# A change to a kernel

A Trainium2 kernel in raw Bass. Each change is traced through the code before it is run; then its result is given, and at the end why.

## The inputs

The reference program's inputs, by name, type and shape:

~~~text
x: float32 [8, 256, 512]
ctx_2048: float32 [8, 256, 512]
mask_Bx1x2048_bf1: bool [8, 1, 512]
mask_1x1xSxS2_fc1: float32 [1, 1, 256, 256]
mask_Bx1xSxS2_ff1: float32 [8, 1, 256, 256]
L0_xattn_Wq: float32 [256, 256]
L0_xattn_bq: float32 [256]
L0_xattn_Wk: float32 [256, 256]
L0_xattn_bk: float32 [256]
L0_xattn_Wv: float32 [256, 256]
L0_xattn_bv: float32 [256]
L1_xattn_ln1_s: float32 [512]
L1_xattn_ln1_b: float32 [512]
L1_xattn_w_qkv: float32 [512, 1536]
L1_xattn_b_qkv: float32 [1536]
L1_xattn_w_ao: float32 [512, 512]
L1_xattn_b_ao: float32 [512]
L1_xattn_ln2_s: float32 [512]
L1_xattn_ln2_b: float32 [512]
L1_xattn_w_q: float32 [512, 512]
L1_xattn_b_q: float32 [512]
L1_xattn_w_kv: float32 [512, 1024]
L1_xattn_b_kv: float32 [1024]
L1_xattn_w_co: float32 [512, 512]
L1_xattn_b_co: float32 [512]
L1_xattn_ln3_s: float32 [512]
L1_xattn_ln3_b: float32 [512]
L1_xattn_w1: float32 [512, 2048]
L1_xattn_b1: float32 [2048]
L1_xattn_w2: float32 [2048, 512]
L1_xattn_b2: float32 [512]
~~~

## The kernel

This version passes the check below. Parts that the changes do not touch are left out, as marked.

~~~python
from contextlib import ExitStack
import numpy as np
import concourse.bass as bass
from concourse import mybir
F32 = mybir.dt.float32
F32R = mybir.dt.float32r
U8 = mybir.dt.uint8
ALU = mybir.AluOpType
ACT = mybir.ActivationFunctionType
AX = mybir.AxisListType.X
P = 128
NB = 8
S = 256
D = 512
NH = 16
SB = S // P
DC = D // P
HG = 4
NG = NH // HG
QD = P // HG
# ... lines 21 to 27 left out
NEVER = 3.0e38
DMA = 16
NEG_LO, IS_LOW, ONE_AT, FAR_AT = range(4)
class Count:
    def __init__(self, sem, per, before=0):
        self.sem, self.per, self.before = sem, per, before
    def at(self, batch, k):
        return batch * self.per + (self.before + k)
    def wait(self, eng, batch, k):
        eng.wait_ge(self.sem, self.at(batch, k))
def every_batch(eng, body):
    body(0, True, False)
    with eng.Fori(1, NB - 1) as batch:
        body(batch, False, False)
    body(NB - 1, False, True)
class Links:
    def __init__(self, eng, sem):
        self.eng, self.sem, self.n, self.base = eng, sem, 0, 0
# ... lines 46 to 67 left out
    at = {0: [("q", 2)], 1: [("k", 2)], 2: [("q", 3)], 3: [("k", 3)], 4: [("v", 1)]}
# ... lines 69 to 73 left out
    index = {name: n for n, name in enumerate(x for step in sorted(at) for x in at[step])}
    return at, index
def layer0(nc, d, g):
    STEPS, UNITS = 32, 16
    at_full, index_full = layer0_items(False)
    at_last, index_last = layer0_items(True)
    A_ITEMS = 5
    X, ident, sel, row, moments = g["X"], g["ident"], g["sel"], g["row"], g["moments"]
    ps = g["ps"]
    SC, PT, OB, IB = 0, 4, 6, 7
    with ExitStack() as ctx:
        def sb(name, shape, dt=F32):
            return ctx.enter_context(nc.sbuf_tensor(name, shape, dt))
        def sem(name):
            return g["whole"].enter_context(nc.semaphore("l0_" + name))
# ... lines 89 to 97 left out
        raw = sb("raw", [P, 2, D])
# ... lines 99 to 130 left out
        s_score = Count(sem("score"), STEPS)
        s_max = Count(sem("max"), STEPS)
        s_exp = Count(sem("exp"), STEPS)
        s_turn = Count(sem("turn"), 2 * STEPS)
# ... lines 135 to 137 left out
        s_item = Count(sem("item"), len(index_full), A_ITEMS)
# ... lines 139 to 141 left out
        s_low = Count(sem("low"), NG)
# ... lines 143 to 153 left out
        def number_of(batch, name, n):
            if n >= 2 or (name, n) == ("v", 1):
                return batch, index_full[(name, n)] + 1
            if isinstance(batch, int) and batch == 0:
                return 0, [("q", 0), ("k", 0), ("q", 1), ("k", 1), ("v", 0)].index((name, n)) + 1 - A_ITEMS
            return batch - 1, index_full[(name, n)] + 1
        def item_at(batch, last, name, n):
            index = index_last if last else index_full
            return index[(name, n)] + 1
        wq, wk, wv = w0[:, :, 0:D], w0[:, :, D:2 * D], w0[:, :, 2 * D:2 * D + S]
        with nc.Block() as block:
            @block.sync
            def _(eng):
# ... lines 167 to 177 left out
                def batch_loads(batch, first, last):
# ... lines 179 to 182 left out
                    for G in range(NG):
# ... lines 184 to 186 left out
                        for k in range(HG):
                            head = HG * (G % 2) + k
                            for j, dst in enumerate((mean_a, second)):
                                src = out_n[QD * k + HD0 * j:QD * k + HD0 * (j + 1), G % 2, :]
# ... lines 191 to 194 left out
            def _(eng):
                def scores(batch, m):
# ... lines 197 to 200 left out
                    for a, b in ((q1, k1), (q2, k2)):
                        for i in range(2):
                            r = slice(QD * (2 * p + i), QD * (2 * p + i + 1))
                            mm = eng.matmul(ps[:, SC + 2 * p + i, :], a[r, G, P * j:P * (j + 1)], b[r, G, :],
                                            start=(a is q1), stop=(a is q2))
                    mm.then_inc(s_score.sem, 1)
                def turn(batch, m):
                    for i in range(2):
                        (s_cpv, s_cpa)[i].wait(eng, batch, m)
                        for c in range(DC):
                            mm = eng.transpose(ps[:, PT + i, P * c:P * (c + 1)], prob[:, m % 2, i, P * c:P * (c + 1)],
                                               ident[:])
                        mm.then_inc(s_turn.sem, 1)
                def pv(batch, u, first):
# ... lines 215 to 221 left out
                    for c in range(DC):
                        for k in range(HG):
                            mm = eng.matmul(ps[QD * k:QD * (k + 1), OB, P * j:P * (j + 1)], v[:, c, HG * G + k, :],
                                            probT[:, u % 2, k, c, :], start=(c == 0), stop=(c == DC - 1))
                    mm.then_inc(s_pv.sem, 1)
                def item(batch, name, n, number):
# ... lines 228 to 230 left out
                    if name in "qk":
                        w, src = (wq, x_in) if name == "q" else (wk, c_in)
                        for c in range(SB):
                            mm = eng.matmul(bank, w[:, c, P * n:P * (n + 1)], src[:, c, :], start=(c == 0), stop=(c == SB - 1))
                    elif name == "v":
                        for t in range(DC):
                            for c in range(SB):
                                mm = eng.matmul(bank[:, P * t:P * (t + 1)], c_in[:, c, P * t:P * (t + 1)],
                                                wv[:, c, P * n:P * (n + 1)], start=(c == 0), stop=(c == SB - 1))
                    elif name == "turn":
                        s_rz.wait(eng, batch, n + 1)
                        for j in range(DC):
                            mm = eng.transpose(ps[0:HG, IB, P * j:P * (j + 1)], rz[:, HG * j:HG * (j + 1)], ident[:])
                    else:
                        mm = eng.matmul(bank, sel[:], rzT[:], start=True, stop=True)
# ... lines 246 to 252 left out
                def batch_steps(batch, first, last):
                    at, index = (at_last, index_last) if last else (at_full, index_full)
                    for m in range(STEPS):
# ... lines 256 to 263 left out
                        for name, n in at.get(m, []):
                            if m == STEPS - 1 and name == "spread":
                                pv(batch, UNITS - 1, first)
                            if m == 17 and name == "q":
                                s_load.wait(eng, batch + 1, 3 * DMA)
# ... lines 269 to 271 left out
            def _(eng):
                def maxima(batch, m):
                    s_score.wait(eng, batch, m + 1)
# ... lines 275 to 296 left out
                def tile(batch, name, n, first, links):
                    if name == "q":
                        s_free.wait(eng, *number_of(batch, name, n))
                        if not first:
                            s_score.wait(eng, batch - 1, 8 * n + 8)
                        links.add(eng.tensor_copy(q_hi[:], raw[:, 0, :]))
                        eng.scalar_tensor_tensor(out=q1[:, n, :], in0=q_hi[:].bitcast(F32), scalar=row[:, NEG_LO:NEG_LO + 1],
                                                 in1=raw[:, 0, :], op0=ALU.mult, op1=ALU.add).then_inc(s_kq.sem, 1)
                    else:
                        s_free.wait(eng, *number_of(batch, name, n))
                        if not first:
                            s_score.wait(eng, batch - 1, 8 * n + 8)
                        eng.tensor_copy(k1[:, n, :], raw[:, 1, :]).then_inc(s_k1.sem, 1)
# ... lines 310 to 312 left out
                def values(batch, hf, first):
                    s_item.wait(eng, *number_of(batch, "v", hf))
                    if not first:
                        s_pv.wait(eng, batch - 1, 8 * hf + 8)
                        s_gv.wait(eng, batch - 1, hf + 1)
                    half = slice(NH // 2 * hf, NH // 2 * (hf + 1))
                    eng.tensor_tensor(v[:, :, half, 0:HD0],
                                      ps[:, IB, :].rearrange("p (c h e) -> p c h e", c=DC, e=HD0),
                                      bv0[:, P * hf:P * (hf + 1)].rearrange("p (h e) -> p h e", e=HD0)[:, None, :, :]
                                      .broadcast_to([P, DC, NH // 2, HD0]), ALU.add).then_inc(s_free.sem, 1)
                links = Links(eng, s_link)
                links.start(0)
                eng.wait_ge(s_set, 6 * DMA)
                links.add(eng.tensor_scalar(b0[:, 0, :], b0[:, 0, :], float(HD0) ** -0.5, None, ALU.mult))
                eng.memset(cnt[:], 0.0).then_inc(s_v0, 1)
                s_load.wait(eng, 0, 3 * DMA)
# ... lines 329 to 337 left out
                def batch_steps(batch, first, last, links):
                    for m in range(STEPS):
# ... lines 340 to 347 left out
                        eng.tensor_copy(probT[:, u % 2, 2 * (m % 2), :, :].rearrange("p c q -> p (c q)"),
                                        ps[:, PT, :]).then_inc(s_cpv.sem, 1)
                        if m % 8 == 7:
                            G = m // 8
                            s_exp.wait(eng, batch, m + 1)
                            if G:
                                s_item.wait(eng, batch, item_at(batch, last, "turn", G - 1))
                            elif not first:
                                s_item.wait(eng, batch - 1, index_full[("turn", NG - 1)] + 1)
                            eng.reciprocal(rz[:], z[:, G % 2, :, :].rearrange("p j h -> p (j h)")).then_inc(s_rz.sem, 1)
                        if (m % 8 == 1 and m > 1) or m == STEPS - 1:
                            G = (m - 1) // 8 if m == STEPS - 1 else m // 8 - 1
                            s_free.wait(eng, batch, item_at(batch, last, "spread", G))
                            s_pv.wait(eng, batch, 4 * G + 4)
                            if G >= 2:
                                s_re[G % 2].wait(eng, batch, 8 * DMA)
                            elif not first:
                                s_re[G % 2].wait(eng, batch - 1, 2 * 8 * DMA)
                            eng.tensor_tensor(out_n[:, G % 2, :], ps[:, OB, :], rz_wide[:], ALU.mult).then_inc(s_norm.sem, 1)
                        if m in (1, 2, 3, 4):
                            tile(batch, "qk"[(m + 1) % 2], 2 + (m - 1) // 2, first, links)
# ... lines 369 to 379 left out
                        if m == 17 and not last:
                            s_load.wait(eng, batch + 1, 3 * DMA)
# ... lines 382 to 385 left out
                            tile(batch + 1, "qk"[m % 2], (m - 18) // 2, False, links)
# ... lines 387 to 391 left out
                def finish_norm(batch, links):
                    s_fin_a.wait(eng, batch, 1)
                    links.add(eng.reciprocal(x_rstd[:], x_rstd[:]))
                    for h in range(SB):
                        ins = eng.tensor_scalar(X[:, batch, h, :], X[:, batch, h, :], x_mean[:, h:h + 1],
                                                x_rstd[:, h:h + 1], ALU.subtract, ALU.mult)
                    ins.then_inc(s_fin_v.sem, 1)
# ... lines 399 to 405 left out
                finish_variance(NB - 1)
                finish_norm(NB - 1, links)
                finish_mask(NB - 1, links)
            @block.scalar
            def _(eng):
                def probabilities(batch, m):
                    G, j, p = m // 8, m // 2 % 4, m % 2
                    s_max.wait(eng, batch, m + 1)
                    for i in range(2):
                        ins = eng.activation(prob[:, m % 2, i, :], ps[:, SC + 2 * p + i, :], ACT.Exp,
                                             bias=nmax[:, m % 4, i:i + 1],
                                             accum_out=z[:, G % 2, j, 2 * p + i:2 * p + i + 1])
                    ins.then_inc(s_exp.sem, 1)
                def take(batch, name, n, first, number):
                    s_item.wait(eng, batch, number + 1)
                    own = batch + 1 if n < 2 and name in "qkv" else batch
                    if name in "qk":
                        k = 0 if name == "q" else 1
                        if not (first and n == 0):
                            s_kq.wait(eng, own, 2 * n + k - 1)
                            s_gkq.wait(eng, own, 2 * n + k - 1)
                        eng.activation(raw[:, k, :], ps[:, IB, :], ACT.Identity, bias=b0[:, k, n:n + 1],
                                       scale=(float(HD0) ** -0.5 if k == 0 else 1.0)).then_inc(s_free.sem, 1)
                    elif name == "turn":
                        eng.activation(rzT[:], ps[0:HG, IB, :], ACT.Copy).then_inc(s_free.sem, 1)
                    elif name == "spread":
                        if not (first and n == 0):
                            s_norm.wait(eng, batch, n)
                        eng.activation(rz_wide[:], ps[:, IB, :], ACT.Copy).then_inc(s_free.sem, 1)
                eng.wait_ge(s_v0, 1)
                for n, (name, tile) in enumerate((("q", 0), ("k", 0), ("q", 1), ("k", 1))):
                    s_item.wait(eng, 0, n + 1 - A_ITEMS)
# ... lines 438 to 441 left out
                    eng.activation(raw[:, k, :], ps[:, IB, :], ACT.Identity, bias=b0[:, k, tile:tile + 1],
# ... lines 443 to 448 left out
                def batch_steps(batch, first, last):
                    at, index = (at_last, index_last) if last else (at_full, index_full)
                    for m in range(STEPS):
# ... lines 452 to 455 left out
                        elif not last:
# ... lines 457 to 460 left out
                        eng.activation(probT[:, u % 2, 2 * (m % 2) + 1, :, :].rearrange("p c q -> p (c q)"),
                                       ps[:, PT + 1, :], ACT.Copy).then_inc(s_cpa.sem, 1)
                        for name, n in at.get(m, []):
                            if name != "v":
                                take(batch, name, n, first and m < 8, index[(name, n)])
                        if not first and m == 9:
                            finish_roots(batch - 1)
                every_batch(eng, batch_steps)
                finish_roots(NB - 1)
            @block.gpsimd
            def _(eng):
                def parts(batch, name, n, first):
                    if name == "q":
                        if not first:
                            s_score.wait(eng, batch - 1, 8 * n + 8)
                        s_free.wait(eng, *number_of(batch, name, n))
                        low, one = (row[:, k:k + 1].broadcast_to([P, D]) for k in (IS_LOW, ONE_AT))
                        eng.tensor_tensor(q_low[:], raw[:, 0, :], low, ALU.mult).then_inc(s_low.sem, 1)
                        s_low.wait(eng, batch, n + 1)
                        eng.tensor_tensor(q2[:, n, :], q_low[:], one, ALU.add).then_inc(s_gkq.sem, 1)
                    else:
# ... lines 482 to 484 left out
                        eng.tensor_tensor(k_rest[:], raw[:, 1, :], k1[:, n, :].bitcast(F32), ALU.subtract)\
                           .then_inc(s_gkq.sem, 1)
                def squares(batch, hf):
                    s_free.wait(eng, *number_of(batch, "v", hf))
                    half = slice(NH // 2 * hf, NH // 2 * (hf + 1))
                    vv = v[:, :, half, 0:HD0]
                    eng.tensor_tensor(v[:, :, half, HD0:2 * HD0], vv, vv, ALU.mult).then_inc(s_gv.sem, 1)
                def finish_a(batch):
                    for by_parity in s_re:
                        by_parity.wait(eng, batch, NG // 2 * 8 * DMA)
                    eng.tensor_tensor(std_a[:], mean_a[:], mean_a[:], ALU.mult).then_inc(s_g, 1)
                    eng.wait_ge(s_g, 2 * batch + 1)
                    eng.tensor_tensor(std_a[:], second[:], std_a[:], ALU.subtract).then_inc(s_fin_g.sem, 1)
                def finish_b(batch):
                    eng.wait_ge(s_set, 6 * DMA)
# ... lines 500 to 502 left out
                    eng.wait_ge(s_set, 6 * DMA)
# ... lines 504 to 506 left out
                eng.wait_ge(s_set, 6 * DMA)
# ... lines 508 to 510 left out
                def batch_parts(batch, first, last):
                    for name, n in (("q", 2), ("k", 2), ("q", 3), ("k", 3)):
                        parts(batch, name, n, first)
                    squares(batch, 1)
                    if not first:
                        finish_a(batch - 1)
                        finish_b(batch - 1)
                    if not last:
                        for name, n in (("q", 0), ("k", 0), ("q", 1), ("k", 1)):
                            parts(batch + 1, name, n, False)
                        squares(batch + 1, 0)
                every_batch(eng, batch_parts)
# ... lines 523 to 531 stand in the diff
    return at
def attention(nc, d, g, which):
# ... lines 534 to 540 stand in the diff
    b_v, b_o = g["b_row"][:, 2 * layer, :], g["b_row"][:, 2 * layer + 1, :]
    SC, PT, OB, IB = 0, 4, 6, 7
    NM = NB if cross else 1
    SCALE = float(HD1) ** -0.5
    def items_of(first, last):
        at = {m: [x for x in names if not (first and x[0] == "out")] for m, names in layer1_items(last).items()}
# ... lines 547 to 553 stand in the diff
        def sem(name):
            return g["whole"].enter_context(nc.semaphore(f"{which}_{name}"))
        mask = sb("mask", [P, NM, SB, S])
        off = sb("off", [P, SB, S])
# ... lines 558 to 565 stand in the diff
        prob = sb("prob", [P, 2, 2, S])
        probT = sb("probT", [P, 2, HG, SB, P])
        z = sb("z", [P, 2, SB, HG])
        rz = sb("rz", [P, SB * HG])
        rzT = sb("rzT", [HG, S])
        rz_wide = sb("rz_wide", [P, S])
        heads = sb("heads", [P, NG, S])
        part = sb("part", [P, D])
        six = sb("six", [P, 6])
        two = sb("two", [P, 2])
# ... lines 576 to 578 left out
        s_ctx = Count(sem("ctx"), DMA)
        s_t = Count(sem("t"), STEPS)
        s_var = sem("var")
        s_root = sem("root")
        s_xn = Count(sem("xn"), SB)
        s_score = Count(sem("score"), STEPS)
        s_max = Count(sem("max"), STEPS)
        s_exp = Count(sem("exp"), STEPS)
        s_turn = Count(sem("turn"), STEPS)
        s_cpv = Count(sem("cpv"), STEPS // 4)
        s_cpa = Count(sem("cpa"), STEPS - STEPS // 4)
        s_pv = Count(sem("pv"), UNITS)
        s_item = Count(sem("item"), len(full_index), BEFORE - FIRST_SHORT)
# ... lines 592 to 597 stand in the diff
        LINKS, LINKS0 = 40, 10
        def index_of(first, last):
            index = items_of(first, last)[1]
            return {x: n + (FIRST_SHORT if first else 0) for x, n in index.items()}
        def number_of(batch, name, n):
            if name == "out":
# ... lines 604 to 610 stand in the diff
            if isinstance(batch, int) and batch == 0:
                return 0, ahead.index((name, n)) + 1 - (BEFORE - FIRST_SHORT)
            if isinstance(batch, int) and batch == 1:
                return 0, index_of(True, False)[(name, n)] + 1
            return batch - 1, full_index[(name, n)] + 1
# ... lines 616 to 622 stand in the diff
        with nc.Block() as block:
            @block.sync
            def _(eng):
                if cross:
                    eng.dma_start(ctxT[:], d["ctxT"][0].rearrange("(c p) s -> p c s", p=P)).then_inc(s_ctx.sem, DMA)
                for n in range(NM):
                    src = (d["mask_cross"][n] if cross else d["mask_self"][n]).rearrange("a (j p) k -> p (a j) k", p=P)
                    eng.dma_start(mask[:, n, :, :], src).then_inc(s_in, DMA)
                if not cross:
# ... lines 632 to 644 stand in the diff
                        eng.dma_start(w2[:, 4 * c:4 * c + 3, :], d["w2"][:, 4 * c:4 * c + 3, :]).then_inc(s_w2, DMA)
                    s_item.wait(eng, *number_of(NB - 1, "out", 1))
                    for c in range(DC):
                        eng.dma_start(w2[:, 4 * c + 3, :], d["w2"][:, 4 * c + 3, :]).then_inc(s_w2, DMA)
                    eng.wait_ge(s_w2, 8 * DMA)
                eng.wait_ge(s_w, DMA)
            @block.tensor
            def _(eng):
# ... lines 653 to 665 stand in the diff
                        copied(eng, batch, m - 2)
                    else:
                        copied(eng, batch, -1)
                    for i in range(2):
                        for c in range(SB):
                            k = SB * i + c
                            mm = eng.transpose(ps[:, PT + m % 2, P * k:P * (k + 1)], prob[:, m % 2, i, P * c:P * (c + 1)],
                                               ident[:])
                    mm.then_inc(s_turn.sem, 1)
                def pv(batch, u, first):
                    T, j = u // 2, u % 2
                    copied(eng, batch, 2 * u + 1)
                    if u % 4 == 0:
                        s_free.wait(eng, *number_of(batch, "v", u // 4))
                    if j == 0 and not (first and u == 0):
                        s_norm.wait(eng, batch, T)
                    for c in range(SB):
                        for k in range(HG):
                            mm = eng.matmul(ps[QD * k:QD * (k + 1), OB, P * j:P * (j + 1)],
                                            v[:, c, QD * (HG * T + k):QD * (HG * T + k + 1)], probT[:, u % 2, k, c, :],
                                            start=(c == 0), stop=(c == SB - 1))
                    mm.then_inc(s_pv.sem, 1)
                def item(batch, name, n, own):
                    where, number = number_of(own, name, n)
                    if not (name == "x" and isinstance(own, int) and own == 0 and n == 0):
                        s_free.wait(eng, where, number - 1)
                    bank = ps[:, IB, :]
                    if name == "x":
                        s_xn.wait(eng, own, SB)
                        for c in range(2):
                            for s in range(SB):
                                mm = eng.transpose(bank[:, S * c + P * s:S * c + P * (s + 1)],
                                                   xn[:, s, P * (2 * n + c):P * (2 * n + c + 1)], ident[:])
                    elif name in "qk":
                        wt, src = (wq, xT) if name == "q" else (wk, ctxT if cross else xT)
                        if cross and name == "k" and n == 0:
                            s_ctx.wait(eng, own, DMA)
                        for T in range(2):
                            for c in range(DC):
                                mm = eng.matmul(bank[:, S * T:S * (T + 1)], wt[:, c, P * (2 * n + T):P * (2 * n + T + 1)],
                                                src[:, c, :], start=(c == 0), stop=(c == DC - 1))
                    elif name == "v":
                        src = ctxT if cross else xT
                        for s in range(SB):
                            for c in range(DC):
                                mm = eng.matmul(bank[:, S * s:S * (s + 1)], src[:, c, P * s:P * (s + 1)],
                                                wv[:, c, S * n:S * (n + 1)], start=(c == 0), stop=(c == DC - 1))
                    elif name == "out":
                        if n == 0:
                            s_norm.wait(eng, own, NG)
                        for T in range(NG):
                            mm = eng.matmul(bank, heads[:, T, P * n:P * (n + 1)], wo[:, T, :], start=(T == 0), stop=(T == NG - 1))
                    elif name == "turn":
                        s_rz.wait(eng, own, n + 1)
                        for j in range(SB):
                            mm = eng.transpose(ps[0:HG, IB, P * j:P * (j + 1)], rz[:, HG * j:HG * (j + 1)], ident[:])
                    else:
                        mm = eng.matmul(bank[:, 0:S], sel[:], rzT[:], start=True, stop=True)
                    mm.then_inc(s_item.sem, 1)
                for name, n in ahead:
# ... lines 726 to 728 left out
                def batch_steps(batch, first, last):
                    at, _ = items_of(first, last)
                    for m in range(STEPS):
# ... lines 732 to 734 left out
                        elif not last:
                            scores(batch + 1, m + 2 - STEPS)
                        turn(batch, m)
                        if m % 2 == 0 and m:
                            pv(batch, m // 2 - 1, first)
                        for name, n in at.get(m, []):
                            if m == STEPS - 1 and name == "spread":
                                pv(batch, UNITS - 1, first)
                            item(batch, name, n, owner(batch, name, n))
                every_batch(eng, batch_steps)
                item(None, "out", 0, NB - 1)
                item(None, "out", 1, NB - 1)
            @block.vector
            def _(eng):
                def mask_off(batch, links):
                    n = batch if cross else 0
                    links.add(eng.tensor_scalar(off[:], mask[:, n, :, :], -1.0, 1.0, ALU.mult, ALU.add))
                    links.add(eng.tensor_scalar(off[:], off[:], OFF, None, ALU.mult))
                def maxima(batch, m):
                    i, j = m % 2, m // 2 % 2
                    s_score.wait(eng, batch, m + 1)
                    n = batch if cross else 0
                    eng.scalar_tensor_tensor(out=t[:, i, :, :], in0=ps[:, SC + 2 * i:SC + 2 * i + 2, 0:S], scalar=-SCALE,
                                             in1=mask[:, n, j, :][:, None, :].broadcast_to([P, 2, S]),
                                             op0=ALU.mult, op1=ALU.mult).then_inc(s_t.sem, 1)
                    eng.wait_ge(s_in, NM * DMA)
                    s_t.wait(eng, batch, m + 1)
                    for k in range(2):
                        ins = eng.tensor_tensor_reduce(t[:, i, k, :], t[:, i, k, :], off[:, j, :], 1.0, NEVER,
                                                       ALU.add, ALU.min, nmax[:, m % 4, k:k + 1])
                    ins.then_inc(s_max.sem, 1)
                def layer_norm(batch):
# ... lines 767 to 778 stand in the diff
                        s_pv.wait(eng, batch - 1, 4 * n + 4)
                    eng.tensor_tensor(v[:, :, S * n:S * (n + 1)], ps[:, IB, :].rearrange("p (s e) -> p s e", s=SB),
                                      b_v[:, S * n:S * (n + 1)][:, None, :].broadcast_to([P, SB, S]), ALU.add)\
                       .then_inc(s_free.sem, 1)
                def residual(batch, s, links):
                    s_item.wait(eng, *number_of(batch, "out", s))
                    eng.tensor_tensor(part[:], ps[:, IB, :], b_o, ALU.add).then_inc(s_free.sem, 1)
                    s_free.wait(eng, *number_of(batch, "out", s))
                    links.add(eng.tensor_tensor(part[:], X[:, batch, s, :], part[:], ALU.add))
                    keep_rows(eng, links, g, batch, s, part[:], six, two)
                links = Links(eng, s_link)
# ... lines 790 to 797 stand in the diff
                maxima(0, 0)
                maxima(0, 1)
                eng.sem_inc(s_link, LINKS0 - links.n)
                def batch_steps(batch, first, last, links):
                    for m in range(STEPS):
                        u, T = m // 2, m // 4
                        if m + 2 < STEPS:
                            maxima(batch, m + 2)
                        elif not last:
                            if m + 2 == STEPS and cross:
# ... lines 808 to 810 left out
                        if m % 4 == 0:
# ... lines 812 to 814 left out
                            eng.tensor_copy(probT[:, u % 2, 2 * (m % 2):2 * (m % 2) + 2, :, :]
                                            .rearrange("p h c q -> p (h c q)"), ps[:, PT + m % 2, :]).then_inc(s_cpv.sem, 1)
                        if m % 4 == 3:
                            s_exp.wait(eng, batch, m + 1)
                            if T:
                                s_item.wait(eng, *number_of(batch, "turn", T - 1))
                            elif not first:
                                s_item.wait(eng, *number_of(batch - 1, "turn", NG - 1))
                            eng.reciprocal(rz[:], z[:, T % 2, :, :].rearrange("p j h -> p (j h)")).then_inc(s_rz.sem, 1)
                        if (m % 4 == 1 and m > 1) or m == STEPS - 1:
                            G = NG - 1 if m == STEPS - 1 else T - 1
                            s_free.wait(eng, *number_of(batch, "spread", G))
                            s_pv.wait(eng, batch, 2 * G + 2)
# ... lines 828 to 845 stand in the diff
                for s in range(SB):
                    residual(NB - 1, s, links)
            @block.scalar
            def _(eng):
                def probabilities(batch, m):
                    T, j, p = m // 4, m // 2 % 2, m % 2
                    s_max.wait(eng, batch, m + 1)
                    for i in range(2):
                        ins = eng.activation(prob[:, m % 2, i, :], t[:, p, i, :], ACT.Exp, scale=-1.0,
                                             bias=nmax[:, m % 4, i:i + 1],
                                             accum_out=z[:, T % 2, j, 2 * p + i:2 * p + i + 1])
                    ins.then_inc(s_exp.sem, 1)
                def take(own, name, n, first):
                    s_item.wait(eng, *number_of(own, name, n))
                    if name == "x":
                        for c in range(2):
                            ins = eng.activation(xT[:, 2 * n + c, :], ps[:, IB, S * c:S * (c + 1)], ACT.Identity,
                                                 bias=g["gb"][:, layer, 1, 2 * n + c:2 * n + c + 1],
# ... lines 864 to 874 stand in the diff
                    else:
                        if not (first and n == 0):
                            s_norm.wait(eng, own, n)
                        ins = eng.activation(rz_wide[:], ps[:, IB, 0:S], ACT.Copy)
# ... lines 879 to 885 stand in the diff
                    at, _ = items_of(first, last)
                    for m in range(STEPS):
                        u = m // 2
                        s_turn.wait(eng, batch, m)
                        if m + 1 < STEPS:
                            probabilities(batch, m + 1)
                        elif not last:
                            probabilities(batch + 1, 0)
                        if m % 4:
                            s_turn.wait(eng, batch, m + 1)
                            if not (first and u < 2):
                                s_pv.wait(eng, batch, u - 1)
                            eng.activation(probT[:, u % 2, 2 * (m % 2):2 * (m % 2) + 2, :, :]
                                           .rearrange("p h c q -> p (h c q)"), ps[:, PT + m % 2, :], ACT.Copy)\
                               .then_inc(s_cpa.sem, 1)
                        for name, n in at.get(m, []):
                            if name not in ("v", "out"):
                                take(owner(batch, name, n), name, n, first and name == "spread")
# ... lines 904 to 925 stand in the diff
    links.add(eng.reciprocal(g["rstd"][:], g["rstd"][:]))
def mlp(nc, d, g):
    X, ident, moments, rstd, ps = g["X"], g["ident"], g["moments"], g["rstd"], g["ps"]
    w1 = g["w_self"]
    w2 = g["w_cross"][:].rearrange("p c (q n) -> p (c q) n", n=D)
    NI = FC // 2
    RING = 4
    XB, HB, YB = 0, 2, 4
    with ExitStack() as ctx:
        def sb(name, shape, dt=F32):
            return ctx.enter_context(nc.sbuf_tensor("mlp_" + name, shape, dt))
        def sem(name):
            return g["whole"].enter_context(nc.semaphore("mlp_" + name))
        xn = sb("xn", [P, SB, D])
        xT = sb("xT", [P, DC, S])
        h = sb("h", [P, RING, 2, S])
# ... lines 942 to 952 left out
        s_out = Count(sem("out"), SB * DMA)
        with nc.Block() as block:
            @block.tensor
            def _(eng):
                def turn(batch, n, first):
# ... lines 958 to 960 left out
                    for c in range(2):
                        for s in range(SB):
                            mm = eng.transpose(ps[:, XB + n, S * c + P * s:S * c + P * (s + 1)],
                                               xn[:, s, P * (2 * n + c):P * (2 * n + c + 1)], ident[:])
                    mm.then_inc(s_xt.sem, 1)
                def hidden(batch, n, first):
# ... lines 967 to 970 left out
                    for i in range(2):
                        for c in range(DC):
                            mm = eng.matmul(ps[:, HB + n % 2, S * i:S * (i + 1)], w1[:, c, P * (2 * n + i):P * (2 * n + i + 1)],
                                            xT[:, c, :], start=(c == 0), stop=(c == DC - 1))
                    mm.then_inc(s_h.sem, 1)
                def output(batch, n, first):
# ... lines 977 to 979 left out
                    for i in range(2):
                        for s in range(SB):
                            mm = eng.matmul(ps[:, YB + s, :], h[:, n % RING, i, P * s:P * (s + 1)], w2[:, 2 * n + i, :],
                                            start=(n == 0 and i == 0), stop=(n == NI - 1 and i == 1))
                    mm.then_inc(s_y.sem, 1)
                turn(0, 0, True)
                turn(0, 1, True)
                def batch_items(batch, first, last):
# ... lines 988 to 991 left out
                    if not last:
                        turn(batch + 1, 0, False)
                        turn(batch + 1, 1, False)
                    output(batch, NI - 1, first)
                every_batch(eng, batch_items)
            @block.scalar
            def _(eng):
                def take_x(batch, first):
                    if not first:
                        s_h.wait(eng, batch - 1, NI)
                    for n in range(2):
                        s_xt.wait(eng, batch, n + 1)
                        for c in range(2):
                            ins = eng.activation(xT[:, 2 * n + c, :], ps[:, XB + n, S * c:S * (c + 1)], ACT.Identity,
                                                 bias=g["gb"][:, 2, 1, 2 * n + c:2 * n + c + 1],
                                                 scale=g["gb"][:, 2, 0, 2 * n + c:2 * n + c + 1])
                        ins.then_inc(s_x.sem, 1)
# ... lines 1009 to 1011 left out
                def batch_items(batch, first, last):
                    for n in range(NI):
# ... lines 1014 to 1016 left out
                        for i in range(2):
                            ins = eng.activation(h[:, n % RING, i, :], ps[:, HB + n % 2, S * i:S * (i + 1)],
                                                 ACT.Gelu_apprx_tanh, bias=g["b1"][:, 2 * n + i:2 * n + i + 1])
                        ins.then_inc(s_gelu.sem, 1)
                    if not last:
                        take_x(batch + 1, False)
                every_batch(eng, batch_items)
            @block.vector
            def _(eng):
                def layer_norm(batch):
                    for s in range(SB):
                        eng.tensor_scalar(xn[:, s, :], X[:, batch, s, :], moments[:, batch, s, 0:1],
                                          rstd[:, batch, s:s + 1], ALU.subtract, ALU.mult).then_inc(s_xn.sem, 1)
# ... lines 1030 to 1032 left out
                layer_norm(0)
                def batch_items(batch, first, last):
                    if not last:
                        s_xt.wait(eng, batch, 2)
                        layer_norm(batch + 1)
# ... lines 1038 to 1040 left out
                    for s in range(SB):
                        eng.tensor_tensor(part[:, s, :], ps[:, YB + s, :], g["b_row"][:, 4, :], ALU.add)\
                           .then_inc(s_part.sem, 1)
                    if not first:
                        s_out.wait(eng, batch - 1, SB * DMA)
# ... lines 1046 to 1050 left out
            def _(eng):
                def batch_out(batch, first, last):
                    for s in range(SB):
                        s_res.wait(eng, batch, s + 1)
                        eng.dma_start(d["out"][batch].rearrange("(s p) n -> p s n", p=P)[:, s, :], res[:, s, :])\
                           .then_inc(s_out.sem, DMA)
                every_batch(eng, batch_out)
                s_out.wait(eng, NB - 1, SB * DMA)
def build(nc, d):
    with ExitStack() as ctx:
        def sb(name, shape, dt=F32):
            return ctx.enter_context(nc.sbuf_tensor(name, shape, dt))
        g = {
# ... lines 1064 to 1075 left out
            "ps": ctx.enter_context(nc.psum_tensor("ps", [P, 8, 512], F32)),
# ... lines 1077 to 1133 left out
~~~

## The check

Each version is built for the chip and then run in the instruction-level simulator with its race detector on. The run must end, and the outputs must be finite and agree with the reference within bounds. A version can fail by a data race, a semaphore race, a deadlock, NaN or inf, wrong values, a read of memory that it has not written, or a refusal by the build. The simulator fills memory that was never written with NaN and refuses most reads of bytes that still belong to an earlier tile.

## Change 1, to the kernel above

~~~diff
--- before.py
+++ after.py
@@ -523,9 +523,10 @@
                 finish_a(NB - 1)
                 finish_b(NB - 1)
 def layer1_items(last):
-    at = {0: [("q", 1)], 1: [("k", 1)], 2: [("out", 0)], 3: [("out", 1)], 4: [("v", 1)]}
+    at = {0: [("v", 1)], 1: [], 2: [("out", 0)], 3: [("out", 1)]}
     if not last:
-        at.update({5: [("x", 0)], 6: [("x", 1)], 7: [("q", 0)], 9: [("k", 0)], 10: [("v", 0)]})
+        at.update({1: [("x", 0), ("x", 1)], 5: [("q", 0)], 6: [("k", 0)], 9: [("v", 0)], 11: [("q", 1)],
+                   14: [("k", 1)]})
     for T in range(NG):
         at.setdefault(4 * T + 3, []).append(("turn", T))
         at.setdefault(min(4 * T + 4, 15), []).append(("spread", T))
@@ -534,7 +535,8 @@
     cross = which == "cross"
     layer = 1 if cross else 0
     STEPS, UNITS = 16, 8
-    BEFORE = 5
+    BEFORE = 7
+    COPIES = 3 * HG
     X, ident, sel, moments, rstd, ps = g["X"], g["ident"], g["sel"], g["moments"], g["rstd"], g["ps"]
     w = g["w_cross"] if cross else g["w_self"]
     wq, wk, wv, wo = (w[:, :, D * k:D * (k + 1)] for k in range(4))
@@ -547,7 +549,7 @@
         return at, {x: n for n, x in enumerate(x for m in sorted(at) for x in at[m])}
     full, full_index = items_of(False, False)
     FIRST_SHORT = 2
-    ahead = [("x", 0), ("x", 1), ("q", 0), ("k", 0), ("v", 0)]
+    ahead = [("x", 0), ("x", 1), ("q", 0), ("k", 0), ("q", 1), ("k", 1), ("v", 0)]
     with ExitStack() as ctx:
         def sb(name, shape, dt=F32):
             return ctx.enter_context(nc.sbuf_tensor(f"{which}_{name}", shape, dt))
@@ -558,8 +560,10 @@
         ctxT = sb("ctxT", [P, DC, S]) if cross else None
         xn = sb("xn", [P, SB, D])
         xT = sb("xT", [P, DC, S])
-        raw = sb("raw", [P, 2, 2, S])
-        qh, ql, kh, kl = (sb(n, [P, NG, S], F32R) for n in ("qh", "ql", "kh", "kl"))
+        low = sb("low", [P, 2, 2, S], F32R)
+        high = sb("high", [P, 2, 2, S], F32R)
+        q_stack = sb("q_stack", [3 * QD, HG, NG, S], F32R)
+        k_stack = sb("k_stack", [3 * QD, HG, NG, S], F32R)
         v = sb("v", [P, SB, D])
         t = sb("t", [P, 2, 2, S])
         nmax = sb("nmax", [P, 4, 2])
@@ -592,6 +596,7 @@
         s_free = Count(sem("free"), len(full_index), BEFORE - FIRST_SHORT)
         s_hi = Count(sem("hi"), 4)
         s_lo = Count(sem("lo"), 4)
+        s_stack = {(name, n): Count(sem(f"stack_{name}{n}"), COPIES * DMA) for name in "qk" for n in range(2)}
         s_rz = Count(sem("rz"), NG)
         s_norm = Count(sem("norm"), NG)
         s_link = sem("link")
@@ -604,7 +609,7 @@
                 if isinstance(batch, int) and batch == NB - 1:
                     return NB - 1, len(index_of(False, True)) + n + 1
                 return batch + 1, full_index[(name, n)] + 1
-            if n == 1 and name != "x" or name in ("turn", "spread"):
+            if (name, n) == ("v", 1) or name in ("turn", "spread"):
                 if isinstance(batch, int):
                     return batch, index_of(batch == 0, batch == NB - 1)[(name, n)] + 1
                 return batch, full_index[(name, n)] + 1
@@ -616,7 +621,7 @@
         def owner(batch, name, n):
             if name == "out":
                 return batch - 1
-            return batch + 1 if name == "x" or (name in "qkv" and n == 0) else batch
+            return batch if (name, n) == ("v", 1) or name in ("turn", "spread") else batch + 1
         def copied(eng, batch, m):
             s_cpv.wait(eng, batch, m // 4 + 1)
             s_cpa.wait(eng, batch, m - m // 4)
@@ -632,13 +637,30 @@
                     eng.dma_start(g["w_cross"][:], d["w_cross"]).then_inc(s_w, DMA)
                 else:
                     eng.dma_start(g["w_self"][:], d["w1"]).then_inc(s_w, DMA)
+                def stack(batch, name, n, first):
+                    k = 0 if name == "q" else 1
+                    if not first:
+                        s_score.wait(eng, batch - 1, 8 * n + 8)
+                    s_lo.wait(eng, batch, 2 * n + 1 + k)
+                    dst = (q_stack, k_stack)[k]
+                    for a, src in enumerate((high, low, high) if name == "q" else (high, high, low)):
+                        for h in range(HG):
+                            eng.dma_start(dst[QD * a:QD * (a + 1), h, 2 * n:2 * n + 2, :].bitcast(F32),
+                                          src[QD * h:QD * (h + 1), k, :, :].bitcast(F32)).then_inc(s_stack[name, n].sem, DMA)
+                for n in range(2):
+                    stack(0, "q", n, True)
+                    stack(0, "k", n, True)
                 def batch_loads(batch, first, last):
                     if not last:
-                        s_item.wait(eng, *number_of(batch, "v", 1))
-                        eng.dma_start(ctxT[:], d["ctxT"][batch + 1].rearrange("(c p) s -> p c s", p=P))\
-                           .then_inc(s_ctx.sem, DMA)
+                        if cross:
+                            s_item.wait(eng, *number_of(batch, "v", 1))
+                            eng.dma_start(ctxT[:], d["ctxT"][batch + 1].rearrange("(c p) s -> p c s", p=P))\
+                               .then_inc(s_ctx.sem, DMA)
+                        for n in range(2):
+                            stack(batch + 1, "q", n, False)
+                            stack(batch + 1, "k", n, False)
+                every_batch(eng, batch_loads)
                 if cross:
-                    every_batch(eng, batch_loads)
                     w2 = g["w_cross"][:].rearrange("p c (q n) -> p (c q) n", n=D)
                     s_item.wait(eng, *number_of(NB - 1, "v", 1))
                     for c in range(DC):
@@ -653,13 +675,11 @@
                 def scores(batch, m):
                     T, j, p = m // 4, m // 2 % 2, m % 2
                     if m % 8 == 0:
-                        s_hi.wait(eng, batch, 2 * (m // 8) + 2)
-                        s_lo.wait(eng, batch, 2 * (m // 8) + 2)
-                    for n, (a, b) in enumerate(((qh, kh), (qh, kl), (ql, kh))):
-                        for i in range(2):
-                            r = slice(QD * (2 * p + i), QD * (2 * p + i + 1))
-                            mm = eng.matmul(ps[:, SC + 2 * p + i, 0:S], a[r, T, P * j:P * (j + 1)], b[r, T, :],
-                                            start=(n == 0), stop=(n == 2))
+                        for name in "qk":
+                            s_stack[name, m // 8].wait(eng, batch, COPIES * DMA)
+                    for i in range(2):
+                        mm = eng.matmul(ps[:, SC + 2 * p + i, 0:S], q_stack[:, 2 * p + i, T, P * j:P * (j + 1)],
+                                        k_stack[:, 2 * p + i, T, :], start=True, stop=True)
                     mm.then_inc(s_score.sem, 1)
                 def turn(batch, m):
                     if m >= 2:
@@ -767,12 +787,10 @@
                     for s in range(SB):
                         eng.tensor_scalar(xn[:, s, :], X[:, batch, s, :], moments[:, batch, s, 0:1],
                                           rstd[:, batch, s:s + 1], ALU.subtract, ALU.mult).then_inc(s_xn.sem, 1)
-                def high(batch, name, n, first):
+                def high_parts(batch, name, n):
                     k = 0 if name == "q" else 1
                     s_free.wait(eng, *number_of(batch, name, n))
-                    if not first:
-                        s_score.wait(eng, batch - 1, 8 * n + 8)
-                    eng.tensor_copy((qh, kh)[k][:, 2 * n:2 * n + 2, :], raw[:, k, :, :]).then_inc(s_hi.sem, 1)
+                    eng.tensor_copy(high[:, k, :, :], low[:, k, :, :].bitcast(F32)).then_inc(s_hi.sem, 1)
                 def values(batch, n, first):
                     s_item.wait(eng, *number_of(batch, "v", n))
                     if not first:
@@ -790,8 +808,9 @@
                 links.start(0)
                 roots_of_variances(eng, g, s_var, s_root, links)
                 layer_norm(0)
-                high(0, "q", 0, True)
-                high(0, "k", 0, True)
+                for n in range(2):
+                    high_parts(0, "q", n)
+                    high_parts(0, "k", n)
                 values(0, 0, True)
                 eng.wait_ge(s_in, NM * DMA)
                 mask_off(0, links)
@@ -828,18 +847,16 @@
                             if G == 0 and not first:
                                 s_item.wait(eng, *number_of(batch - 1, "out", 1))
                             eng.tensor_tensor(heads[:, G, :], ps[:, OB, 0:S], rz_wide[:], ALU.mult).then_inc(s_norm.sem, 1)
-                        if m in (0, 1):
-                            high(batch, "qk"[m], 1, first)
+                        if m == 0 and not last:
+                            s_item.wait(eng, *number_of(batch, "x", 1))
+                            layer_norm(batch + 1)
+                        if m == 1:
+                            values(batch, 1, first)
                         if m in (2, 3) and not first:
                             residual(batch - 1, m - 2, links)
-                        if m == 4:
-                            values(batch, 1, first)
-                            if not last:
-                                s_item.wait(eng, *number_of(batch, "x", 1))
-                                layer_norm(batch + 1)
-                        if m in (8, 10) and not last:
-                            high(batch + 1, "qk"[m // 2 - 4], 0, False)
-                        if m == 11 and not last:
+                        if m in (6, 7, 12, 15) and not last:
+                            high_parts(batch + 1, "qkqk"[(6, 7, 12, 15).index(m)], m // 8)
+                        if m == 10 and not last:
                             values(batch + 1, 0, False)
                 linked_batches(eng, s_link, batch_steps, LINKS0, LINKS)
                 links.start(NB * LINKS + LINKS0)
@@ -864,11 +881,12 @@
                                                  scale=g["gb"][:, layer, 0, 2 * n + c:2 * n + c + 1])
                     elif name in "qk":
                         k = 0 if name == "q" else 1
-                        if not (n == 0 and first):
-                            s_hi.wait(eng, own, 2 * n + k - 1)
-                            s_lo.wait(eng, own, 2 * n + k - 1)
+                        if n:
+                            s_stack[name, 0].wait(eng, own, COPIES * DMA)
+                        elif not first:
+                            s_stack[name, 1].wait(eng, own - 1, COPIES * DMA)
                         for T in range(2):
-                            ins = eng.activation(raw[:, k, T, :], ps[:, IB, S * T:S * (T + 1)], ACT.Identity,
+                            ins = eng.activation(low[:, k, T, :].bitcast(F32), ps[:, IB, S * T:S * (T + 1)], ACT.Identity,
                                                  bias=g["b_feat"][:, 2 * layer + k, 2 * n + T:2 * n + T + 1])
                     elif name == "turn":
                         ins = eng.activation(rzT[:], ps[0:HG, IB, 0:S], ACT.Copy)
@@ -879,7 +897,7 @@
                     ins.then_inc(s_free.sem, 1)
                 eng.wait_ge(s_var, 1)
                 eng.activation(rstd[:], rstd[:], ACT.Sqrt).then_inc(s_root, 1)
-                for name, n in ahead[:4]:
+                for name, n in ahead[:6]:
                     take(0, name, n, True)
                 probabilities(0, 0)
                 def batch_steps(batch, first, last):
@@ -904,22 +922,15 @@
                 every_batch(eng, batch_steps)
             @block.gpsimd
             def _(eng):
-                def low(batch, name, n, first):
-                    k = 0 if name == "q" else 1
-                    s_hi.wait(eng, batch, 2 * n + 1 + k)
-                    hi, lo = ((qh, ql), (kh, kl))[k]
-                    half = slice(2 * n, 2 * n + 2)
-                    eng.tensor_tensor(lo[:, half, :], raw[:, k, :, :], hi[:, half, :].bitcast(F32), ALU.subtract)\
-                       .then_inc(s_lo.sem, 1)
-                low(0, "q", 0, True)
-                low(0, "k", 0, True)
-                def batch_parts(batch, first, last):
-                    low(batch, "q", 1, first)
-                    low(batch, "k", 1, first)
-                    if not last:
-                        low(batch + 1, "q", 0, False)
-                        low(batch + 1, "k", 0, False)
-                every_batch(eng, batch_parts)
+                def low_parts(batch):
+                    for n in range(2):
+                        for k in range(2):
+                            s_hi.wait(eng, batch, 2 * n + 1 + k)
+                            eng.tensor_tensor(low[:, k, :, :], low[:, k, :, :].bitcast(F32), high[:, k, :, :].bitcast(F32),
+                                              ALU.subtract).then_inc(s_lo.sem, 1)
+                low_parts(0)
+                with eng.Fori(1, NB) as batch:
+                    low_parts(batch)
 def roots_of_variances(eng, g, s_var, s_root, links):
     eng.tensor_scalar(g["rstd"][:], g["moments"][:, :, :, 1], EPS, None, ALU.add).then_inc(s_var, 1)
     eng.wait_ge(s_root, 1)
~~~

### Trace

1. Diff in order.
 - `layer1_items`: `v1` moves to step 0. `x0`,`x1` go to step 1, `q0`,`k0`,`v0` to 5, 6, 9, and `q1`,`k1` to 11, 14. Those from `x0` on exist only if not `last`.
 - `BEFORE` 5→7, new `COPIES` = 12, `ahead` has seven items.
 - Buffers: `raw`, `qh`, `ql`, `kh`, `kl` give way to `low`, `high`, `q_stack`, `k_stack`.
 - Four semaphores `s_stack`.
 - `number_of` and `owner`: only `v1`, `turn`, `spread` belong to the present batch.
 - Sync: `stack` copies, 12 DMAs per (name, n), in both layers.
 - Tensor `scores`: one matmul with 96 contraction rows per head, into banks `SC + 2p + i`.
 - Vector: `high_parts`, with `layer_norm`, `values` at other steps.
 - Scalar `take` writes `low` and waits on `s_stack`.
 - GpSimd `low_parts` works in place.

2. Space. In KiB per partition: `q_stack` and `k_stack` are 4·4·256·4 = 16 each, `low` and `high` 4 each, total 40. Removed: `raw` 4 and four of 4, total 20. Growth is 20. The allocations of `g` are left out, so the total cannot be formed.

3. Operands of `scores`. `q_stack[:, 2p+i, T, P*j:P*(j+1)]` is [96, 128] and `k_stack[:, 2p+i, T, :]` is [96, 256], both from partition 0. The output has 256 columns, within one bank. Row blocks are (high, low, high) against (high, high, low), giving hh + lh + hl, the three products of the old loop. Both DMA sides are `.bitcast(F32)`, so no cast is asked of a hardware queue. Whether the builder accepts a DMA as producer of an F32R operand the Trainium skill does not say; this stays a small refusal risk.

4. Is `low`/`high` overwritten while a DMA reads it? `take` for `q1` waits `s_stack["q", 0]` of the same batch at 192 per batch, i.e. all 12 copies in full. For `q0` of a later batch it waits `s_stack["q", 1].wait(eng, own - 1, COPIES * DMA)`. `high_parts` waits `s_free`, which `take` increments afterwards. Both buffers are covered. Each semaphore counts one group, and the next group's data cannot exist before the full count was seen, so the Trainium skill's warning about two DMAs filling one count does not bite.

5. Is a stack overwritten before the scores have read it? `stack` waits `s_score.wait(eng, batch - 1, 8 * n + 8)`; half n is read at m = 8n to 8n+7. In the other direction `scores` waits `s_stack[name, m // 8]` at m = 0 and 8. Closed both ways.

6. Prologue. Vector does q0, k0, q1, k1; GpSimd waits `s_hi` 1, 2, 3, 4; sync waits `s_lo` 1, 2, 3, 4; scalar's `q1` waits `s_stack["q", 0]`. Each link depends only on earlier ones, so no cycle.

7. Does the item count fit? `full_index` has `v1`, `x0`, `x1`, `out0`, `out1`, `q0`, `k0`, `v0`, `q1`, `k1` plus 4 `turn` and 4 `spread`: 18. `before` = 7 − 2 = 5. The first `ahead` item gets 1 − 5 = −4, absolute 1. Seven are done before batch 0, whose `v1` has index 0 + 2 + 1 = 3, absolute 8. Batch 0 has 16 items, ending at 23 = 18 + 5. Batch 1 starts at 24. Full batches continue exactly, so batch 7 begins after 7·18 + 5 = 131.

8. A middle batch, `out0`. Sorted steps give v1 = 0, x0 = 1, x1 = 2, out0 = 3, out1 = 4. `number_of` gives `batch + 1, full_index[(name, n)] + 1` = 4; tensor waits `s_free` at base + 3. Before it `v1`, `x0`, `x1` were freed, three increments. Batch 1 handles `out` of batch 0 the same way. It fits.

9. The last batch, batch 7. `layer1_items(True)` skips the `update`, so step 1 stays `[]`. The order is v1 = 0, out0 = 1, out1 = 2, turn0 = 3. Which number does `out0` get? The owner is batch 6, an int different from `NB - 1`, so the first branch is not taken and the return is `batch + 1, full_index[("out", 0)] + 1` = (7, 4). The true number is 2. In the old table the items before `out` were `q1`, `k1` in both forms, so the full and last indices agreed; now `x0`, `x1` precede it only in the full form.

10. What follows? In `item`, tensor runs `s_free.wait(eng, where, number - 1)` = `s_free.wait(eng, 7, 3)`, absolute 131 + 3 = 134. Increments available: 131, and one more from `values(7, 1, ...)` for `v1`, giving 132. Further ones would come from `residual`, from `take` of `turn`/`spread`, all of which wait on `s_item` increments that tensor issues only after `out0`. Vector at m = 2 waits in `residual(6, 0)` for `s_item` at (7, 4) = 135, with `s_item` at 132. So nothing raises `s_free` to 134.

11. Could the hidden lines of `number_of` repair that? The old lines 602 to 610 are contiguous between the listing and the hunk: `if name == "out":`, the `NB - 1` test, then the return. No case for batch `NB - 2` stands there. The other numbers in batch 7 (`v1`, `turn`, `spread`) go through `index_of(batch == 0, batch == NB - 1)` and are right; `out` of batch 7 uses `len(index_of(False, True))` and is right too.

12. Remaining moves. `v1` written at vector m = 1 waits `s_pv.wait(eng, batch - 1, 4 * n + 4)` and is first read by unit 4. `xT` is rewritten after the `x` transposes at step 1, which follow `v1` at step 0 on tensor's queue, where the Trainium skill states that matmuls complete in program order. `ctxT` is reloaded after `v1`'s item, its last reader; the next `k0` waits `s_ctx`. No fault in these.

13. Weighing. The certain fault is the wait at step 2 of batch 7, already in the self-attention layer: tensor needs 134 on `s_free` and at most 132 can come, while vector waits on tensor. It holds on every schedule. The F32R producer rule and the unseen space total could refuse the build earlier, but nothing printed shows it. The forecast is a hang in the last batch.

Verdict before the run: it deadlocks (chance of passing: 3 in 100).

### Result

The version deadlocked.

~~~text
DeadlockException: Deadlock detected!
simulate(): machine quiescent with 11 timeline(s) still parked — deadlock:
  Core 0: PE waits for ACT, ACT waits for PE.
  The program has branches, so an instruction said to be still to come may never run.
  Core 0: PE is stuck at I-6478 (EventSemaphore, just before kernel.py:737): self_free (Sem144) is 132 and must be >= 134. ACT I-7877 (Activation, kernel.py:892) would add 1, but comes 2 instructions after I-7874, where ACT is stuck; 11 more instructions would add to it.
  Core 0: ACT is stuck at I-7874 (EventSemaphore, just before kernel.py:916): self_turn (Sem139) is 115 and must be >= 116. PE I-6491 (Matmult, kernel.py:692) would add 1, but comes 11 instructions after I-6478, where PE is stuck; 12 more instructions would add to it.
  Core 0: PL is stuck at I-8017 (EventSemaphore, just before kernel.py:929): barrier_Pool_Activation_PE_DVE_SP_gather (Sem96) is 1 and must be >= 4. SP I-10728 (Drain, just before kernel.py:1066) wou
~~~

## Trying a fix

Steps 9 and 10 found it. PE is parked with `self_free` at 132, needing 134: `number_of(6, "out", 0)` used the full table in batch 7. ACT, at `self_turn` 115 of 116, only waits behind PE. The short table is needed there; the message is cut at SP.

~~~diff
--- before.py
+++ after.py
@@ -609,5 +609,5 @@
                 if isinstance(batch, int) and batch == NB - 1:
                     return NB - 1, len(index_of(False, True)) + n + 1
-                return batch + 1, full_index[(name, n)] + 1
+                return batch + 1, index_of(False, isinstance(batch, int) and batch == NB - 2)[(name, n)] + 1
             if (name, n) == ("v", 1) or name in ("turn", "spread"):
                 if isinstance(batch, int):
~~~

For batch 6 the numbers become 2 and 3 of batch 7: tensor then waits for 132, which is there, and `residual` and the `heads` wait use the same function. Other batches keep the full table. No count or space changes. Vector likely gets batch 7 as an integer, as the `turn` numbers already need. The cross layer and the final values have not yet been run, so a hidden second fault remains possible. Chance of passing: 88 in 100.

The patched version passed the check.

The pass confirms that both layers now run to the end with values within bounds; the patched version was not run on a chip. The patch cures the fault by giving `out` of batch 6 its true number. It adds no wait and gives up no part of the change. The forecast's "Vector likely gets batch 7 as an integer" rested on left-out lines, and the run agrees with it.

## Why change 1 failed

A wait for a count that only increments held up behind that wait could reach never ends; the rule comes from the code and the message. Before the change `("q", 1)` and `("k", 1)` preceded `out` in full and last batches alike, so the full index was right for both. The waits are ordinary semaphore waits, so a chip would hang too (not run there); the Trainium skill's page "Debugging Trainium Hangs" lists unsatisfiable semaphore waits as a cause.

The trace in hindsight. Step 9 decided it, with step 10's arithmetic, and both hold. Step 2 rested on left-out allocations of `g`, and step 3 left open whether a DMA may produce an F32R operand. The message comes from the simulator after a finished build, so both build doubts are settled for this check. The trace named no second fault, and the patched version showed none in this check.

To carry over. When an item table is reordered and some items are missing from some batches, recompute each item's number in those batches, above all for work carried over from the batch before, and check that no wait uses the full table's index there where the two tables differ.
